# A change to a kernel

A Trainium2 kernel in raw Bass. Each change is traced through the code before it is run; then its result is given, and at the end why.

## The inputs

The reference program's inputs, by name, type and shape:

~~~text
x: float32 [2, 2048, 512]
cond_1024: float32 [2, 512]
L0_cond_W1: float32 [512, 512]
L0_cond_b1: float32 [512]
L0_cond_W2: float32 [512, 512]
L0_cond_b2: float32 [512]
L1_cond_W_z: float32 [512, 512]
L1_cond_U_z: float32 [512, 512]
L1_cond_C_z: float32 [512, 512]
L1_cond_b_z: float32 [512]
L1_cond_W_r: float32 [512, 512]
L1_cond_U_r: float32 [512, 512]
L1_cond_C_r: float32 [512, 512]
L1_cond_b_r: float32 [512]
L1_cond_W: float32 [512, 512]
L1_cond_U: float32 [512, 512]
L1_cond_C: float32 [512, 512]
L1_cond_b: float32 [512]
~~~

## The kernel

This version passes the check below. Lines that stand in the diff are not repeated here, as marked.

~~~python
from contextlib import ExitStack
import concourse.bass as bass
from concourse import mybir
ALU = mybir.AluOpType
ACT = mybir.ActivationFunctionType
# ... lines 6 to 16 stand in the diff
    K = D // P
    S = K * B
    HC = K // 2
    HS = S // 2
    TB = P // B
    NB = T // TB
# ... lines 23 to 33 stand in the diff
    with ExitStack() as ctx:
        def sb(name, shape, dt=F32):
            return ctx.enter_context(nc.sbuf_tensor(name, shape, dt))
        def psum(name):
            return ctx.enter_context(nc.psum_tensor(name, [P, 512], F32))
        ident = sb("ident", [P, P])
        w_in = sb("w_in", [P, GM, K, P])
        w_stage = sb("w_stage", [P, K, P])
        u_raw = sb("u_raw", [P, G, K, D])
        u_part = sb("u_part", [P, G, PARTS, K, D], F16)
        c_in = sb("c_in", [P, G, K, D])
        mlp_w = sb("mlp_w", [P, 2, K, D])
        mlp_wT = sb("mlp_wT", [P, 2, K, D])
        condT = sb("condT", [P, K, B])
        bias_in = sb("bias_in", [P, 5, K])
        mlp_pre = sb("mlp_pre", [P, 2, S])
        mlp_tanh = sb("mlp_tanh", [P, 2, S])
        mlp_sig = sb("mlp_sig", [P, 2, S])
        hidden = sb("hidden", [P, S])
        gate2 = sb("gate2", [P, S])
        v_raw = sb("v_raw", [P, G, S])
        v_bias = sb("v_bias", [P, GM, B])
        u_max = sb("u_max", [P, G])
        u_all = sb("u_all", [P, G])
        u_lim = sb("u_lim", [P, G])
        u_pow = sb("u_pow", [P, G])
# ... lines 60 to 66 stand in the diff
        xp = sb("xp", [P, GM, 2 * TB, 2, B])
# ... lines 68 to 114 stand in the diff
            xb = [x[bb].rearrange("(n t) d -> n t d", t=TB) for bb in range(B)]
            ob = [out[bb].rearrange("(n t) d -> n t d", t=TB) for bb in range(B)]
            def load_x(n):
                for bb in range(B):
                    sp.dma_start(x_tok[bb * TB:(bb + 1) * TB, :], xb[bb][n]).then_inc(s["x_in"], 16)
            def store_out(n):
                for bb in range(B):
                    sp.dma_start(ob[bb][n], o_tok[bb * TB:(bb + 1) * TB, :]).then_inc(s["out_st"], 16)
            for n, w in enumerate((W1, W2)):
                sp.dma_start(mlp_w[:, n], chunked(w)).then_inc(s["ld_mlp"], 16)
            for k in range(K):
                sp.dma_start(condT[:, k, :], cond[:, k * P:(k + 1) * P].rearrange("b p -> p b"),
                             allow_slow_non_contiguous=True).then_inc(s["ld_misc"], 16)
            for n, v in enumerate((b1, b2, b_r, b_z, b)):
                sp.dma_start(bias_in[:, n, :], v.rearrange("(c p) -> p c", p=P),
                             allow_slow_non_contiguous=True).then_inc(s["ld_misc"], 16)
            load_x(0)
            for n, w in enumerate(UG):
                sp.dma_start(u_raw[:, n], chunked(w)).then_inc(s["ld_u"], 16)
            for n, w in enumerate(WG):
                for m in range(K):
                    sp.dma_start(w_in[:, n * K + m], chunked(w)[:, :, m * P:(m + 1) * P]).then_inc(s["ld_w"], 16)
            for n, w in enumerate(CG):
                sp.dma_start(c_in[:, n], chunked(w)).then_inc(s["ld_c"], 16)
            sp.wait_ge(s["x_tr"], 1)
            load_x(1)
            sp.wait_ge(s["w_ok"], G)
            with sp.Fori(0, NB) as n:
                sp.wait_ge(s["x_tr"], sp.snap(n + 2))
                load_x(sp.snap((n + 2) % NB))
                with sp.Fori(0, GM) as i:
                    sp.wait_ge(s["proj_mm"], sp.snap(n * GM + i + 1))
                    sp.dma_start(w_stage[:, :, :], w_in[:, i]).then_inc(s["wst_in"], 16)
                sp.wait_ge(s["o_ev"], sp.snap(n + 1))
                store_out(sp.snap((n + (NB - 1)) % NB))
            sp.wait_ge(s["o_ev"], NB + 1)
            store_out(NB - 1)
            sp.wait_ge(s["x_in"], BYTES * (NB + 2))
            sp.wait_ge(s["out_st"], BYTES * (NB + 2))
        @block.gpsimd
        def _(pool):
            nc.gpsimd.memset(ident[:, :], 0.0).then_inc(s["ident_zero"], 1)
# ... lines 157 to 176 stand in the diff
        @block.tensor
        def _(pe):
            pe.wait_ge(s["ident_ok"], 1)
            for bank in ps_h:
                for q in range(4):
                    last = nc.tensor.matmul(bank[:, q * P:(q + 1) * P], ident[:, :], ident[:, :], start=(q == 0), stop=False,
                                            skip_group_check=True)
            last.then_inc(s["h_open"], 1)
            def transpose_block(bank, src):
                for c in range(K):
                    last = nc.tensor.transpose(bank[:, c * P:(c + 1) * P], src(c), ident[:, :])
                return last
            pe.wait_ge(s["ld_mlp"], 16 * 2)
            for n in range(2):
                for ki in range(K):
                    i = n * K + ki
                    if i >= 2:
                        pe.wait_ge(s["mlp_ev"], i - 1)
                    transpose_block((ps_x, ps_p)[i % 2],
                                    lambda c: mlp_w[:, n, c, ki * P:(ki + 1) * P]).then_inc(s["mlp_tr"], 1)
            pe.wait_ge(s["ld_misc"], 16 * (5 + K))
            pe.wait_ge(s["mlp_ev"], 2 * K)
            def small_product(bank, col, weight, rhs):
                for m in range(K):
                    for k in range(K):
# ... lines 202 to 210 stand in the diff
                return nc.tensor.matmul(bank[:, col:col + P], weight[:, k, :],
                                        y_next[:, k * B:(k + 1) * B, :].rearrange("p b t -> p (b t)"),
                                        start=(k == 0), stop=(k == K - 1))
# ... lines 214 to 233 stand in the diff
                end = (H_SLOT if g == H else SLOT) * m + WIDE
                to = bank[:, end - repeats * n * RUN:end].rearrange("p (r a c) -> p r a c", a=n, c=RUN)
                return nc.tensor.matmul(to[:, :, :, 0:run], u_part[:, g, part, k, gm * P:(gm + 1) * P],
                                        runs.unsqueeze(1).broadcast_to([P, repeats, n, run]),
                                        start=first and g != H, stop=False, skip_group_check=True)
# ... lines 239 to 245 stand in the diff
                    return last
                pe.wait_ge(s[src + "0"], t1)
                product(0, first, opens=True)
                product(1, first[:ahead], opens=True)
# ... lines 250 to 265 stand in the diff
                            pe.wait_ge(s["wst_in"], proj[0])
                            pe.wait_ge(s["y_ok"], proj[1])
                        if u < K:
                            last = projection(ps_p, 0, w_stage, u)
                        if u == K - 1:
                            last.then_inc(s["proj_mm"], 1)
                    if turn is not None and u == 0:
                        pe.wait_ge(s["x_in"], turn[0])
                        transpose_block(ps_x, lambda c: x_tok[:, c * P:(c + 1) * P]).then_inc(s["x_tr"], 1)
                    if turn is not None and u == 2:
# ... lines 276 to 282 stand in the diff
                steps(pe.snap(n * TB), TURN, turn=(pe.snap(n * BYTES + 2 * BYTES), nb))
                y_count = pe.snap(n * 2 + 4)
# ... lines 285 to 296 stand in the diff
            act.wait_ge(s["scale_ok"], 1)
            for g in range(G):
                A(u_part[:, g, 0], u_raw[:, g], ACT.Copy, scale=u_scale[:, g:g + 1]).then_inc(s["uhi"], 1)
            def seed(banks, g, at):
                if g == H:
# ... lines 302 to 324 stand in the diff
            def steps(t0, count, ring, turn=None, proj=None):
                for u in range(count):
                    t1 = act.snap(t0 + (u + 1))
                    if proj is not None and u == K:
                        act.wait_ge(s["proj_mm"], act.snap(proj[2] + 2))
                        store_projection(proj[0], proj[1], 0)
# ... lines 331 to 352 stand in the diff
                    if turn is not None and u in (1, 2):
                        act.wait_ge(s["o_sum"], act.snap(turn * 2 + (u - 2)))
                        A(y_cur[:, half[u - 1], :], y_next[:, half[u - 1], :], ACT.Copy).then_inc(s["y_copied"], 1)
                    if turn is not None and u == 3:
                        put_out(turn)
# ... lines 358 to 364 stand in the diff
                with act.Fori(0, GM) as i:
                    steps(act.snap(n * TB + i * BODY + TURN), BODY, act.snap((n % 2) * TB + i * BODY + TURN),
                          proj=(i, other, act.snap(n * GM + i)))
# ... lines 368 to 374 stand in the diff
            V = nc.vector
            for i in range(2 * K):
                dve.wait_ge(s["mlp_tr"], i + 1)
                V.tensor_copy(mlp_wT[:, i // K, i % K, :], (ps_x, ps_p)[i % 2][:, :]).then_inc(s["mlp_ev"], 1)
            dve.wait_ge(s["ld_misc"], 16 * (5 + K))
            def bcast(v):
                return v.unsqueeze(2).broadcast_to([P, K, B])
# ... lines 382 to 388 stand in the diff
                dve.wait_ge(s[nm + "_sig"], 1)
                if n == 0:
                    dve.wait_ge(s["mlp1_pre"], 1)
                    V.tensor_tensor(hidden[:, :], mlp_pre[:, 0, :], mlp_sig[:, 0, :], ALU.mult).then_inc(s["mlp1_h"], 1)
                else:
                    V.tensor_scalar(gate2[:, :], mlp_sig[:, 1, :], 2.0, None, ALU.add).then_inc(s["gate_ok"], 1)
            dve.wait_ge(s["ld_u"], 16 * G)
            for g in range(G):
                V.tensor_reduce(u_max[:, g:g + 1], u_raw[:, g].rearrange("p k n -> p (k n)"), AX_X, ALU.max,
                                apply_absolute_value=True).then_inc(s["umax_ok"], 1)
            mlp_layer(0)
            dve.wait_ge(s["uall_ok"], 1)
            V.tensor_scalar(u_lim[:, :], u_all[:, :], 1e-20, 1e20, ALU.max, ALU.min).then_inc(s["upow"], 1)
            dve.wait_ge(s["upow"], 1)
            V.tensor_scalar(u_pow[:, :].bitcast(I32), u_lim[:, :].bitcast(I32), EXP_MASK, None,
                            ALU.bitwise_and).then_inc(s["upow"], 1)
            dve.wait_ge(s["upow"], 2)
# ... lines 406 to 415 stand in the diff
            for g in range(G):
                wg = w_in[:, g * K:(g + 1) * K].rearrange("p m k n -> p (m k n)")
                V.tensor_scalar(wg, wg, pre_scale[:, g:g + 1], None, ALU.mult).then_inc(s["w_ok"], 1)
            mlp_layer(1)
            dve.wait_ge(s["gate_ok"], 1)
            def make_y(part, nb, n=None):
                dve.wait_ge(s["x_tr"], nb)
                if n is not None:
                    dve.wait_ge(s["y_copied"], dve.snap(n * 2 + (part + 1)))
                V.tensor_tensor(y_next[:, half[part], :], ps_x[:, :].rearrange("p (c t) -> p c t", t=TB)[:, half[part], :],
                                gate2[:, half[part]].unsqueeze(2).broadcast_to([P, HS, TB]), ALU.mult).then_inc(s["y_ok"], 1)
            for part in range(2):
                make_y(part, 1)
            for g in range(G):
                dve.wait_ge(s["uhi"], g + 1)
                flat = lambda a: a.rearrange("p k n -> p (k n)")
                V.scalar_tensor_tensor(flat(u_part[:, g, 1]), flat(u_raw[:, g]), u_scale[:, g:g + 1],
# ... lines 433 to 504 stand in the diff
            def steps(t0, count, turn=None):
                for u in range(count):
                    state(dve.snap(t0 + (u + 1)))
                    gates(dve.snap(t0 + (u + 2)))
                    if turn is not None and u < 2:
                        make_out(u, turn[0])
                    if turn is not None and u >= 2:
                        make_y(u - 2, turn[2], turn[1])
            gates(1)
            with dve.Fori(0, NB) as n:
                other = dve.snap(((n + 1) % 2) * TB)
                steps(dve.snap(n * TB), TURN, turn=(other, n, dve.snap(n + 2)))
                with dve.Fori(0, GM) as i:
                    steps(dve.snap(n * TB + i * BODY + TURN), BODY)
            dve.wait_ge(s["copied"], 1)
            for part in range(2):
                make_out(part, (NB - 1) % 2 * TB)
_INS = ["x", "cond_1024", "L0_cond_W1", "L0_cond_b1", "L0_cond_W2", "L0_cond_b2",
        "L1_cond_W_z", "L1_cond_U_z", "L1_cond_C_z", "L1_cond_b_z",
        "L1_cond_W_r", "L1_cond_U_r", "L1_cond_C_r", "L1_cond_b_r",
        "L1_cond_W", "L1_cond_U", "L1_cond_C", "L1_cond_b"]
def kernel(**inputs):
    import numpy as _np
    import concourse.bacc as _bacc
    from concourse import mybir as _mybir
    from concourse.bass_utils import run_bass_kernel_spmd as _run
    nc = _bacc.Bacc("TRN2", target_bir_lowering=False, num_devices=1)
    arrays, args = {}, []
    for name in _INS:
        a = _np.ascontiguousarray(inputs[name])
        arrays[f"in_{name}"] = a
        args.append(nc.dram_tensor(f"in_{name}", a.shape, _mybir.dt.from_np(a.dtype), kind="ExternalInput").ap())
    shape = inputs["x"].shape
    args.append(nc.dram_tensor("out_dram", shape, _mybir.dt.float32, kind="ExternalOutput").ap())
    gru_kernel(nc, *args)
    r = _run(nc, [arrays], core_ids=[0])
    return r.results[0]["out_dram"]
~~~

## The check

Each version is built for the chip and then run in the instruction-level simulator with its race detector on. The run must end, and the outputs must be finite and agree with the reference within bounds. A version can fail by a data race, a semaphore race, a deadlock, NaN or inf, wrong values, a read of memory that it has not written, or a refusal by the build. The simulator fills memory that was never written with NaN and refuses most reads of bytes that still belong to an earlier tile.

## Change 1, to the kernel above

~~~diff
--- before.py
+++ after.py
@@ -6,11 +6,13 @@
 F32 = mybir.dt.float32
 F16 = mybir.dt.float16
 I32 = mybir.dt.int32
-AX_X = mybir.AxisListType.X
+AX_X, AX_XY = mybir.AxisListType.X, mybir.AxisListType.XY
 RMAX = bass.bass_isa.ReduceOp.max
 P = 128
 R, Z, H = 0, 1, 2
-H_SCALE = 2.0 ** 13
+PART_SCALE = 2.0 ** 13
+H_SCALE = 4.0
+TINY, HUGE = 1e-20, 1e20
 EXP_MASK = 0x7F800000
 def gru_kernel(nc, x, cond, W1, b1, W2, b2, W_z, U_z, C_z, b_z, W_r, U_r, C_r, b_r, W, U, C, b, out):
     B, T, D = x.shape
@@ -23,11 +25,12 @@
     G = 3
     GM = G * K
     PARTS = 2
-    ADDENDS = (2 * PARTS + 1, 2 * PARTS + 1, PARTS)
-    STEP, RUN, WIDE = 3, 12, 48
+    STREAMS = (PARTS, PARTS, 1)
+    STEP, HIGH, LOW, RUN, WIDE = 7, 2, 6, 24, 48
+    AGAIN = LOW - HIGH
     SLOT = WIDE + RUN
     PITCH = HS * STEP + RUN - B * STEP
-    KEEP, NEW = 0, PARTS
+    KEEP, NEW = 0, 1
     BODY = TB // GM
     TURN = TB - GM * BODY
     assert BODY > K and TURN >= 3
@@ -60,7 +63,7 @@
         u_inv = sb("u_inv", [P, G])
         u_scale = sb("u_scale", [P, G])
         pre_scale = sb("pre_scale", [P, G])
-        tanh_scale = sb("tanh_scale", [P, G])
+        act_scale = sb("act_scale", [P, G])
         x_tok = sb("x_tok", [P, D])
         y_next = sb("y_next", [P, S, TB])
         y_cur = sb("y_cur", [P, S, TB])
@@ -68,47 +71,45 @@
         hist = sb("hist", [P, S, 2 * TB])
         oT = sb("oT", [P, S, TB])
         o_tok = sb("o_tok", [P, D])
-        r_scan = sb("r_scan", [P, S, STEP])
-        n_scan = sb("n_scan", [P, S, STEP])
-        h_cur, z_mul = r_scan[:, :, STEP - 1], n_scan[:, :, STEP - 1]
-        z_keep = r_scan[:, :, 1]
-        h_part = sb("h_part", [P, 2 * 2 * PARTS * PITCH + RUN], F16)
-        rh_part = sb("rh_part", [P, 2 * PARTS * PITCH + RUN], F16)
+        h_fac, z_fac = (sb(f"{n}_fac", [P, S, STEP]) for n in "hz")
+        r_term, k_term, n_term = (sb(f"{n}_term", [P, S, STEP]) for n in "rkn")
+        UP_H, UP_N = PART_SCALE / H_SCALE, PART_SCALE / 2
+        ROUND_H, ROUND_N = (1.5 * 2.0 ** 23 * bound / 2 ** 11 for bound in (H_SCALE, 2.0))
+        h_cur, z_two, z_keep, cand = h_fac[:, :, 1], z_fac[:, :, 1], k_term[:, :, 0], n_term[:, :, 0]
+        h_part = sb("h_part", [P, 2 * PARTS * PITCH + RUN], F16)
+        rh_part = sb("rh_part", [P, 2 * PITCH + RUN], F16)
         th_z = sb("th_z", [P, S])
         keep = sb("keep", [P, S])
         zn = sb("zn", [P, S])
-        ps_z, ps_x, ps_o, ps_p = (psum(f"ps_{n}") for n in ("z", "x", "o", "p"))
-        pair_r, pair_h = (ctx.enter_context(nc.psum_tensor(f"pair_{n}", [P, 2, 512], F32)) for n in "rh")
-        ps_r, ps_h = ([pair[:, hf, :] for hf in range(2)] for pair in (pair_r, pair_h))
+        h_inv = sb("h_inv", [P, S])
+        ps_x, ps_p = (psum(f"ps_{n}") for n in "xp")
+        pair_r, pair_z, pair_h = (ctx.enter_context(nc.psum_tensor(f"pair_{n}", [P, 2, 512], F32)) for n in "rzh")
+        ps_r, ps_z, ps_h = ([pair[:, hf, :] for hf in range(2)] for pair in (pair_r, pair_z, pair_h))
         SUM = 256
         H_SLOT, H_SUM = 256, 128
-        def cols(bank, g, m0, m1):
-            runs = bank[:, SLOT * m0:SLOT * m1].rearrange("p (m a c) -> p m a c", c=RUN, m=m1 - m0)
-            return runs[:, :, SLOT // RUN - ADDENDS[g]:, STEP - 1:STEP * B:STEP]
+        def addends(banks):
+            runs = banks[:, 0:SLOT * HC].rearrange("p (m a c) -> p m a c", c=RUN, m=HC)[:, :, :, 0:B * STEP]
+            return runs.rearrange("p m a (b c) -> p m b a c", c=STEP)[:, :, :, :, HIGH:LOW + 1:AGAIN]
         def candidate_cols(banks):
-            runs = banks.rearrange("p (m c) -> p m c", c=H_SLOT)[:, :, WIDE - PARTS * RUN:WIDE]
-            return runs.rearrange("p m (a c) -> p m a c", c=RUN)[:, :, :, STEP - 1:STEP * B:STEP]
+            runs = banks.rearrange("p (m c) -> p m c", c=H_SLOT)[:, :, WIDE - RUN:WIDE - RUN + B * STEP]
+            return runs.rearrange("p m (b c) -> p m c b", c=STEP)[:, :, HIGH:LOW + 1:AGAIN]
         names = ("ld_misc ld_mlp ld_u ld_c ld_w ident_zero ident_ok "
                  "mlp_tr mlp_ev mlp1_mm mlp1_pre mlp1_th mlp1_sig mlp1_h mlp2_mm mlp2_pre mlp2_th mlp2_sig gate_ok "
                  "v_mm v_raw_ok v_ok umax_ok uall_ok upow scale_ok uhi u_ok w_ok "
                  "x_in x_tr y_ok y_copied proj0_mm proj0_ok wst_in proj_mm xp_ok o_sum o_tr o_ev out_st "
-                 "seed0 h_open h0_ready r0_mm r1_mm z_mm z_keep h_ok h0_mm h1_mm r0_sum r1_sum z_sum h0_sum h1_sum r0_th r1_th z_th h0_th h1_th "
-                 "rhi0 rhi1 rh0 rh1 khi keep_ok nhi0 nhi1 hs0 hs1 copied scan_zero rh_zero")
+                 "seed0 seed_room h_open h0_ready r0_mm r1_mm z0_mm z1_mm keep0 keep1 h_ok h0_mm h1_mm r0_sum r1_sum z0_sum z1_sum h0_sum h1_sum r0_in r1_in z0_th z1_th n0_in n1_in "
+                 "rh0 rh1 z0_two z1_two keep_ok inv_ok hs0 hs1 copied cleared")
         s = {n: ctx.enter_context(nc.semaphore("s_" + n)) for n in names.split()}
         block = ctx.enter_context(nc.Block())
         chunked = lambda w: w.rearrange("(c p) n -> p c n", p=P)
         kb = lambda a: a.rearrange("p (k b) -> p k b", b=B)
         UG, WG, CG = (U_r, U_z, U), (W_r, W_z, W), (C_r, C_z, C)
         half = (slice(0, HS), slice(HS, S))
-        by_half = lambda a: a.rearrange("p (h s) -> p h s", h=2)
-        def part_of(parts, count, hf, part):
+        def part_of(parts, count, hf, part=0):
             at = (hf * count + part) * PITCH
             return parts[:, at:at + HS * STEP]
-        def place(parts, count, hf, part, step=STEP - 1):
-            return part_of(parts, count, hf, part).rearrange("p (s c) -> p s c", c=STEP)[:, :, step]
-        def keep_place():
-            both = h_part[:, 0:2 * 2 * PARTS * PITCH].rearrange("p (h a s c) -> p h a s c", h=2, a=2 * PARTS, c=STEP)
-            return both[:, :, KEEP, 0:HS, STEP - 1]
+        both = lambda t: t[:, :, 0:AGAIN + 1:AGAIN]
+        twice = lambda a: a.unsqueeze(2).broadcast_to([P, a.shape[1], 2])
         BYTES = 16 * B
         @block.sync
         def _(sp):
@@ -157,20 +158,20 @@
             pool.wait_ge(s["ident_zero"], 1)
             nc.gpsimd.affine_select(out=ident[:, :], in_=ident[:, :], compare_op=ALU.not_equal, fill=1.0,
                                     base=0, pattern=[[-1, P]], channel_multiplier=1).then_inc(s["ident_ok"], 1)
-            nc.gpsimd.memset(r_scan[:, :, :], 0.0)
-            nc.gpsimd.memset(n_scan[:, :, :], 0.0)
-            nc.gpsimd.memset(rh_part[:, :], 0.0).then_inc(s["rh_zero"], 1)
-            nc.gpsimd.memset(h_part[:, :], 0.0).then_inc(s["scan_zero"], 1)
-            pool.wait_ge(s["rh_zero"], 1)
-            for hf in range(2):
-                for step in range(STEP - 1):
-                    nc.gpsimd.memset(place(rh_part, PARTS, hf, 0, step), -1.0)
+            for t in (h_fac, z_fac, r_term, k_term, n_term):
+                nc.gpsimd.memset(t[:, :, :], 0.0).then_inc(s["cleared"], 1)
+            nc.gpsimd.memset(h_part[:, :], 0.0)
+            nc.gpsimd.memset(rh_part[:, :], 0.0)
             nc.gpsimd.memset(hist[:, :, TB:2 * TB], 0.0)
             nc.gpsimd.memset(y_cur[:, :, :], 0.0)
-            pool.wait_ge(s["scan_zero"], 1)
-            for hf in range(2):
-                nc.gpsimd.memset(place(h_part, 2 * PARTS, hf, KEEP, 0), -1.0)
-                nc.gpsimd.memset(place(h_part, 2 * PARTS, hf, NEW, 0), -1.0).then_inc(s[f"hs{hf}"], 1)
+            pool.wait_ge(s["cleared"], 5)
+            for t, up in ((h_fac, UP_H), (z_fac, UP_N)):
+                nc.gpsimd.memset(t[:, :, HIGH:LOW + 1:AGAIN], up)
+                nc.gpsimd.memset(t[:, :, HIGH + 1], -1.0 / up)
+            for t, rounding, up in ((r_term, ROUND_H, UP_H), (k_term, ROUND_H, UP_H), (n_term, ROUND_N, UP_N)):
+                nc.gpsimd.memset(t[:, :, 1], rounding)
+                last = nc.gpsimd.memset(t[:, :, HIGH], -rounding * up)
+            last.then_inc(s["r0_in"], 1)
             nc.gpsimd.memset(xp[:, :, :, :, :], 0.0).then_inc(s["h0_ready"], 1)
             pool.wait_ge(s["umax_ok"], G)
             nc.gpsimd.partition_all_reduce(u_all[:, :], u_max[:, :], P, RMAX).then_inc(s["uall_ok"], 1)
@@ -202,9 +203,9 @@
                         last = nc.tensor.matmul(bank[:, col + m * B:col + (m + 1) * B], weight[:, k, m * P:(m + 1) * P],
                                                 rhs[:, k, :], start=(k == 0), stop=(k == K - 1))
                 return last
-            small_product(ps_o, 0, mlp_wT[:, 0], condT).then_inc(s["mlp1_mm"], 1)
+            small_product(ps_z[1], 0, mlp_wT[:, 0], condT).then_inc(s["mlp1_mm"], 1)
             pe.wait_ge(s["mlp1_h"], 1)
-            small_product(ps_o, 0, mlp_wT[:, 1], kb(hidden[:, :])).then_inc(s["mlp2_mm"], 1)
+            small_product(ps_z[1], 0, mlp_wT[:, 1], kb(hidden[:, :])).then_inc(s["mlp2_mm"], 1)
             pe.wait_ge(s["x_in"], BYTES)
             transpose_block(ps_x, lambda c: x_tok[:, c * P:(c + 1) * P]).then_inc(s["x_tr"], 1)
             def projection(bank, col, weight, k):
@@ -214,20 +215,20 @@
             pe.wait_ge(s["w_ok"], G)
             pe.wait_ge(s["y_ok"], 2)
             pe.wait_ge(s["gate_ok"], 1)
-            for g, bank in enumerate((ps_x, ps_o, ps_p)):
+            for g, bank in enumerate((ps_x, ps_z[1], ps_p)):
                 for m in range(K):
                     for k in range(K):
                         last = projection(bank, m * P, w_in[:, g * K + m], k)
                 last.then_inc(s["proj0_mm"], 1)
             pe.wait_ge(s["ld_c"], 16 * G)
             for g in range(G):
-                last = small_product(ps_z, g * S, c_in[:, g], condT)
+                last = small_product(ps_z[0], g * S, c_in[:, g], condT)
             last.then_inc(s["v_mm"], 1)
             pe.wait_ge(s["u_ok"], G)
             pe.wait_ge(s["seed0"], G)
             pe.wait_ge(s["h0_ready"], 1)
             def tile(bank, m, g, gm, k, part, parts, first=False, closing=False):
-                n = ADDENDS[g] if g == H else ADDENDS[g] - 1
+                n = STREAMS[g]
                 at = k // HC * n * PITCH + k % HC * B * STEP
                 repeats, run = (1, B * STEP) if closing else (WIDE // (n * RUN), RUN)
                 runs = parts[:, at:at + n * PITCH].rearrange("p (a c) -> p a c", c=PITCH)[:, :, 0:run]
@@ -239,7 +240,7 @@
             def staggered(banks, g, parts, src, name, t1):
                 first, second = ([(m, k, part) for m in range(HC) for k in range(kh * HC, (kh + 1) * HC) for part in range(PARTS)]
                                  for kh in range(2))
-                ahead = 5 if g == R else 3
+                ahead = 7 if g == R else 2
                 def product(mh, tiles, opens=False, closes=False):
                     for n, (m, k, part) in enumerate(tiles):
                         last = tile(banks[mh], m, g, mh * HC + m, k, part, parts, opens and n == 0, closes and n == len(tiles) - 1)
@@ -250,16 +251,17 @@
                 pe.wait_ge(s[src + "1"], t1)
                 product(0, second, closes=True).then_inc(s[name + "0_mm"], 1)
                 product(1, first[ahead:] + second, closes=True).then_inc(s[name + "1_mm"], 1)
-            def update_gate():
-                tiles = [(m, k, part) for m in range(K) for k in range(K) for part in range(PARTS)]
+            def update_gate(hf):
+                tiles = [(m, k, part) for m in range(HC) for k in range(K) for part in range(PARTS)]
                 for n, (m, k, part) in enumerate(tiles):
-                    last = tile(ps_z, m, Z, m, k, part, h_part, n == 0, n == len(tiles) - 1)
-                last.then_inc(s["z_mm"], 1)
+                    last = tile(ps_z[hf], m, Z, hf * HC + m, k, part, h_part, n == 0, n == len(tiles) - 1)
+                last.then_inc(s[f"z{hf}_mm"], 1)
             def steps(t0, count, proj=None, turn=None):
                 for u in range(count):
                     t1 = pe.snap(t0 + (u + 1))
                     staggered(ps_r, R, h_part, "hs", "r", t1)
-                    update_gate()
+                    for hf in range(2):
+                        update_gate(hf)
                     staggered(ps_h, H, rh_part, "rh", "h", t1)
                     if proj is not None:
                         if u == 0:
@@ -276,7 +278,7 @@
                         put_out(turn[1])
             def put_out(nb):
                 pe.wait_ge(s["o_sum"], nb * 2 if isinstance(nb, int) else pe.snap(nb * 2))
-                transpose_block(ps_o, lambda c: oT[:, c * B:(c + 1) * B, :].rearrange("p b t -> p (b t)"))\
+                transpose_block(ps_p, lambda c: oT[:, c * B:(c + 1) * B, :].rearrange("p b t -> p (b t)"))\
                     .then_inc(s["o_tr"], 1)
             with nc.Fori(0, NB, engines=[mybir.EngineType.PE], hint_back_edge=True) as n:
                 nb = pe.snap(n + 1)
@@ -285,12 +287,13 @@
                 with pe.Fori(0, GM) as i:
                     steps(pe.snap(n * TB + i * BODY + TURN), BODY, proj=(pe.snap((n * GM + i + 1) * 16), y_count))
             staggered(ps_r, R, h_part, "hs", "r", T + 1)
-            update_gate()
+            update_gate(0)
             put_out(NB + 1)
         @block.scalar
         def _(act):
             A = nc.scalar.activation
             act.sem_inc(s["out_st"], BYTES)
+            nc.scalar.preload_act_table_set("sigmoid_and_others")
             for n, nm in enumerate(("mlp1", "mlp2")):
                 act.wait_ge(s[nm + "_pre"], 1)
                 A(mlp_tanh[:, n, :], mlp_pre[:, n, :], ACT.Tanh, scale=0.5).then_inc(s[nm + "_th"], 1)
@@ -302,23 +305,33 @@
                     return A(candidate_cols(banks.rearrange("p h c -> p (h c)")),
                              xp[:, g * K:(g + 1) * K, at].rearrange("p m a b -> p m a b"), ACT.Copy)
                 src = xp[:, g * K:(g + 1) * K, at, 0]
-                if g == Z:
-                    return A(cols(banks, Z, 0, K)[:, :, ADDENDS[Z] - 1, :], src, ACT.Copy)
                 to = banks[:, :, 0:SLOT * HC].rearrange("p h (m c) -> p h m c", c=SLOT)
-                return A(to[:, :, :, WIDE + STEP - 1:WIDE + STEP * B:STEP],
+                return A(to[:, :, :, WIDE + HIGH:WIDE + STEP * B:STEP],
                          src.rearrange("p (h m) b -> p h m b", h=2), ACT.Copy)
             act.wait_ge(s["h0_ready"], 1)
             act.wait_ge(s["proj0_ok"], 2 * G)
+            act.wait_ge(s["seed_room"], 2)
             act.wait_ge(s["h_open"], 1)
-            for g, banks in ((R, pair_r), (Z, ps_z), (H, pair_h)):
+            for g, banks in ((R, pair_r), (Z, pair_z), (H, pair_h)):
                 seed(banks, g, 0).then_inc(s["seed0"], 1)
-            scale_reg = [act.alloc_register(f"tanh_scale_{g}") for g in range(G)]
-            for g in range(G):
-                act.reg_load(scale_reg[g], tanh_scale[0:1, g:g + 1].bitcast(I32))
-            def tanh(to, bank, g, n, wait, t1, done):
-                act.wait_ge(s[wait], t1)
+            scale_reg = [act.alloc_register(f"act_scale_{g}") for g in range(G)]
+            for g in range(G):
+                act.reg_load(scale_reg[g], act_scale[0:1, g:g + 1].bitcast(I32))
+            def total_of(bank, g):
                 at = H_SUM if g == H else SUM
-                A(to, bank[:, at:at + n], ACT.Tanh, scale=scale_reg[g]).then_inc(s[done], 1)
+                return bank[:, at:at + HS]
+            def reset_gate(hf, t1):
+                act.wait_ge(s[f"r{hf}_sum"], t1)
+                A(both(r_term[:, half[hf]]), twice(total_of(ps_r[hf], R)), ACT.Sigmoid, scale=scale_reg[R]).then_inc(s[f"r{hf}_in"], 1)
+            def update_gate(hf, t1):
+                act.wait_ge(s[f"z{hf}_sum"], t1)
+                A(th_z[:, half[hf]], total_of(ps_z[hf], Z), ACT.Tanh, scale=scale_reg[Z]).then_inc(s[f"z{hf}_th"], 1)
+            def kept_share(hf, t1):
+                act.wait_ge(s[f"z{hf}_th"], t1)
+                A(both(k_term[:, half[hf]]), twice(th_z[:, half[hf]]), ACT.Copy, scale=-0.5, bias=0.5).then_inc(s[f"keep{hf}"], 1)
+            def candidate(hf, t1):
+                act.wait_ge(s[f"h{hf}_sum"], t1)
+                A(both(n_term[:, half[hf]]), twice(total_of(ps_h[hf], H)), ACT.Tanh, scale=scale_reg[H]).then_inc(s[f"n{hf}_in"], 1)
             def store_projection(i, ring, bb):
                 return A(xp[:, i, bass.ds(ring, TB), 0, bb], ps_p[:, bb * TB:(bb + 1) * TB], ACT.Identity,
                          bias=v_bias[:, i, bb:bb + 1])
@@ -331,22 +344,18 @@
                     prv = act.snap(ring + (u - 1) if u else (ring + (2 * TB - 1)) % (2 * TB))
                     nxt = act.snap(ring + (u + 1) if u < count - 1 else (ring + count) % (2 * TB))
                     for hf in range(2):
-                        tanh(r_scan[:, half[hf], 1], ps_r[hf], R, HS, f"r{hf}_sum", t1, f"r{hf}_th")
+                        reset_gate(hf, t1)
                     A(hist[:, :, bass.ds(prv, 1)], h_cur.unsqueeze(2), ACT.Copy)
                     if proj is not None and u == K:
                         store_projection(proj[0], proj[1], 1).then_inc(s["xp_ok"], 1)
-                    tanh(th_z[:, :], ps_z, Z, S, "z_sum", t1, "z_th")
-                    storing = proj is not None and u % BODY == K
-                    if not storing:
-                        seed(pair_r, R, nxt)
-                    act.wait_ge(s["z_th"], t1)
-                    A(z_keep, th_z[:, :], ACT.Copy, scale=-0.5, bias=0.5).then_inc(s["z_keep"], 1)
-                    A(z_mul, th_z[:, :], ACT.Copy, scale=H_SCALE / 2, bias=H_SCALE / 2)
-                    if storing:
-                        seed(pair_r, R, nxt)
-                    tanh(n_scan[:, half[0], 1], ps_h[0], H, HS, "h0_sum", t1, "h0_th")
-                    seed(ps_z, Z, nxt)
-                    tanh(n_scan[:, half[1], 1], ps_h[1], H, HS, "h1_sum", t1, "h1_th")
+                    update_gate(0, t1)
+                    seed(pair_r, R, nxt)
+                    kept_share(0, t1)
+                    update_gate(1, t1)
+                    kept_share(1, t1)
+                    candidate(0, t1)
+                    seed(pair_z, Z, nxt)
+                    candidate(1, t1)
                     if proj is not None and u == K:
                         act.wait_ge(s["xp_ok"], act.snap(proj[2] + 1))
                     seed(pair_h, H, nxt)
@@ -358,7 +367,7 @@
             def put_out(nb):
                 act.wait_ge(s["o_tr"], nb)
                 act.wait_ge(s["out_st"], nb * BYTES if isinstance(nb, int) else act.snap(nb * BYTES))
-                A(o_tok[:, :], ps_o[:, :], ACT.Copy).then_inc(s["o_ev"], 1)
+                A(o_tok[:, :], ps_p[:, :], ACT.Copy).then_inc(s["o_ev"], 1)
             with act.Fori(0, NB) as n:
                 other = act.snap(((n + 1) % 2) * TB)
                 steps(act.snap(n * TB), TURN, act.snap((n % 2) * TB), act.snap(n + 1))
@@ -368,7 +377,7 @@
             act.wait_ge(s["h_ok"], T)
             A(hist[:, :, (T - 1) % (2 * TB)], h_cur, ACT.Copy).then_inc(s["copied"], 1)
             for hf in range(2):
-                tanh(r_scan[:, half[hf], 1], ps_r[hf], R, HS, f"r{hf}_sum", T + 1, f"r{hf}_th")
+                reset_gate(hf, T + 1)
             put_out(NB + 1)
         @block.vector
         def _(dve):
@@ -382,7 +391,7 @@
             def mlp_layer(n):
                 nm = ("mlp1", "mlp2")[n]
                 dve.wait_ge(s[nm + "_mm"], 1)
-                V.tensor_tensor(kb(mlp_pre[:, n, :]), kb(ps_o[:, 0:S]), bcast(bias_in[:, n, :]),
+                V.tensor_tensor(kb(mlp_pre[:, n, :]), kb(ps_z[1][:, 0:S]), bcast(bias_in[:, n, :]),
                                 ALU.add).then_inc(s[nm + "_pre"], 1)
                 dve.wait_ge(s[nm + "_th"], 1)
                 V.tensor_scalar(mlp_sig[:, n, :], mlp_tanh[:, n, :], 0.5, 0.5, ALU.mult, ALU.add).then_inc(s[nm + "_sig"], 1)
@@ -406,10 +415,10 @@
             V.tensor_scalar(u_inv[:, :].bitcast(I32), u_pow[:, :].bitcast(I32), EXP_MASK, None,
                             ALU.bitwise_xor).then_inc(s["upow"], 1)
             for g in range(G):
-                V.tensor_scalar(tanh_scale[:, g:g + 1], u_pow[:, g:g + 1], 2.0 ** -28, None, ALU.mult)
+                V.tensor_scalar(act_scale[:, g:g + 1], u_pow[:, g:g + 1], 2.0 ** (-28 if g == Z else -27), None, ALU.mult)
             dve.wait_ge(s["upow"], 3)
             for g in range(G):
-                V.tensor_scalar(pre_scale[:, g:g + 1], u_inv[:, g:g + 1], 2.0 ** (27 if g == H else 26), None, ALU.mult)
+                V.tensor_scalar(pre_scale[:, g:g + 1], u_inv[:, g:g + 1], 2.0 ** 26, None, ALU.mult)
             V.tensor_scalar(u_scale[:, :], u_inv[:, :], 2.0 ** 13, None, ALU.mult).then_inc(s["scale_ok"], 1)
             dve.wait_ge(s["ld_w"], 16 * GM)
             dve.wait_ge(s["scale_ok"], 1)
@@ -433,72 +442,83 @@
                                        flat(u_part[:, g, 0]), ALU.mult, ALU.subtract).then_inc(s["u_ok"], 1)
             dve.wait_ge(s["v_mm"], 1)
             for g in range(G):
-                last = V.tensor_tensor(kb(v_raw[:, g, :]), kb(ps_z[:, g * S:(g + 1) * S]), bcast(bias_in[:, 2 + g, :]), ALU.add)
+                last = V.tensor_tensor(kb(v_raw[:, g, :]), kb(ps_z[0][:, g * S:(g + 1) * S]), bcast(bias_in[:, 2 + g, :]), ALU.add)
             last.then_inc(s["v_raw_ok"], 1)
             dve.wait_ge(s["v_raw_ok"], 1)
             for g in range(G):
                 last = V.tensor_scalar(v_bias[:, g * K:(g + 1) * K, :], kb(v_raw[:, g, :]), pre_scale[:, g:g + 1], None, ALU.mult)
             last.then_inc(s["v_ok"], 1)
             dve.wait_ge(s["v_ok"], 1)
-            for g, bank in enumerate((ps_x, ps_o, ps_p)):
+            for g, bank in enumerate((ps_x, ps_z[1], ps_p)):
                 dve.wait_ge(s["proj0_mm"], g + 1)
                 src = bank[:, :].rearrange("p (m b t) -> p m t b", b=B, t=TB)
                 for bb in range(B):
                     V.tensor_tensor(xp[:, g * K:(g + 1) * K, 0:TB, 0, bb], src[:, :, :, bb],
                                     v_bias[:, g * K:(g + 1) * K, bb:bb + 1].broadcast_to([P, K, TB]),
                                     ALU.add).then_inc(s["proj0_ok"], 1)
+            dve.wait_ge(s["proj0_ok"], 2 * G)
+            for banks in (pair_r, pair_z):
+                V.memset(banks[:, :, 0:SLOT * HC].rearrange("p h (m c) -> p h m c", c=SLOT)[:, :, :, WIDE:SLOT],
+                         0.0).then_inc(s["seed_room"], 1)
             dve.wait_ge(s["h0_ready"], 1)
             dve.sem_inc(s["proj_mm"], 1)
-            def total(bank, g, m, done):
-                return V.tensor_reduce(bank[:, SUM:SUM + m * B].rearrange("p (m b) -> p m b", b=B),
-                                       cols(bank, g, 0, m).rearrange("p m a b -> p m b a"), AX_X, ALU.add).then_inc(s[done], 1)
+            def total(banks, hf, name):
+                V.tensor_reduce(banks[hf][:, SUM:SUM + HS].rearrange("p (m b) -> p m b", b=B),
+                                addends(banks[hf]), AX_XY, ALU.add).then_inc(s[f"{name}{hf}_sum"], 1)
             def candidate_total(hf):
                 V.tensor_reduce(ps_h[hf][:, H_SUM:H_SUM + HS].rearrange("p (m b) -> p m b", b=B),
                                 candidate_cols(ps_h[hf]).rearrange("p m a b -> p m b a"), AX_X, ALU.add).then_inc(s[f"h{hf}_sum"], 1)
-            def low(parts, count, hi, hf, factors):
-                return V.tensor_tensor_scan(part_of(parts, count, hf, hi + 1), factors[:, half[hf]].rearrange("p s c -> p (s c)"),
-                                     part_of(parts, count, hf, hi), 0.0, ALU.mult, ALU.subtract)
+            def both_parts(to, hf, factors, terms):
+                return V.tensor_tensor_scan(to, factors[:, half[hf]].rearrange("p s c -> p (s c)"),
+                                            terms[:, half[hf]].rearrange("p s c -> p (s c)"), 0.0, ALU.mult, ALU.add)
             def gates(t1):
-                def gated_high(hf):
-                    dve.wait_ge(s[f"r{hf}_th"], t1)
-                    V.scalar_tensor_tensor(place(rh_part, PARTS, hf, 0), r_scan[:, half[hf], 1], 1.0,
-                                           h_cur[:, half[hf]], ALU.add, ALU.mult).then_inc(s[f"rhi{hf}"], 1)
-                def gated_low(hf):
-                    dve.wait_ge(s[f"rhi{hf}"], t1)
-                    low(rh_part, PARTS, 0, hf, r_scan).then_inc(s[f"rh{hf}"], 1)
                 for hf in range(2):
                     dve.wait_ge(s[f"r{hf}_mm"], t1)
-                    total(ps_r[hf], R, HC, f"r{hf}_sum")
-                for hf in range(2):
-                    gated_high(hf)
-                    gated_low(hf)
-                dve.wait_ge(s["z_mm"], t1)
-                total(ps_z, Z, K, "z_sum")
+                    total(ps_r, hf, "r")
+                def gated(hf):
+                    dve.wait_ge(s[f"r{hf}_in"], t1 if hf else (t1 * 2 if isinstance(t1, int) else dve.snap(t1 * 2)))
+                    both_parts(part_of(rh_part, 1, hf), hf, h_fac, r_term).then_inc(s[f"rh{hf}"], 1)
+                gated(0)
+                dve.wait_ge(s["z0_mm"], t1)
+                total(ps_z, 0, "z")
+                gated(1)
             def state(t1):
+                def z_twice(hf):
+                    dve.wait_ge(s[f"z{hf}_th"], t1)
+                    V.tensor_scalar(z_fac[:, half[hf], 1:AGAIN + 2:AGAIN], twice(th_z[:, half[hf]]), 1.0, TINY,
+                                    ALU.add, ALU.add).then_inc(s[f"z{hf}_two"], 1)
+                def z_inverse(hf):
+                    dve.wait_ge(s[f"z{hf}_two"], t1)
+                    V.reciprocal(z_fac[:, half[hf], AGAIN], z_two[:, half[hf]]).then_inc(s[f"n{hf}_in"], 1)
+                def kept(hf):
+                    dve.wait_ge(s[f"keep{hf}"], t1)
+                    both_parts(part_of(h_part, PARTS, hf, KEEP), hf, h_fac, k_term)
+                def new(hf):
+                    dve.wait_ge(s[f"n{hf}_in"], t2)
+                    both_parts(part_of(h_part, PARTS, hf, NEW), hf, z_fac, n_term).then_inc(s[f"hs{hf}"], 1)
+                t2 = dve.snap(t1 * 2)
+                dve.wait_ge(s["z1_mm"], t1)
+                total(ps_z, 1, "z")
+                z_twice(0)
                 dve.wait_ge(s["h0_mm"], t1)
                 candidate_total(0)
-                dve.wait_ge(s["z_keep"], t1)
-                V.tensor_tensor(keep_place(), by_half(z_keep), by_half(h_cur), ALU.mult).then_inc(s["khi"], 1)
-                def keep_low(hf):
-                    dve.wait_ge(s["khi"], t1)
-                    low(h_part, 2 * PARTS, KEEP, hf, r_scan)
-                def new_high(hf):
-                    dve.wait_ge(s[f"h{hf}_th"], t1)
-                    V.tensor_tensor(place(h_part, 2 * PARTS, hf, NEW), z_mul[:, half[hf]],
-                                    n_scan[:, half[hf], 1], ALU.mult).then_inc(s[f"nhi{hf}"], 1)
-                def new_low(hf):
-                    dve.wait_ge(s[f"nhi{hf}"], t1)
-                    low(h_part, 2 * PARTS, NEW, hf, n_scan).then_inc(s[f"hs{hf}"], 1)
+                z_twice(1)
+                z_inverse(0)
+                kept(0)
                 dve.wait_ge(s["h1_mm"], t1)
                 candidate_total(1)
-                for hf in range(2):
-                    new_high(hf)
-                    keep_low(hf)
-                    new_low(hf)
-                V.tensor_tensor(zn[:, :], z_mul, n_scan[:, :, 1], ALU.mult)
-                V.tensor_tensor(keep[:, :], z_keep, h_cur, ALU.mult).then_inc(s["keep_ok"], 1)
+                new(0)
+                z_inverse(1)
+                kept(1)
+                new(1)
+                V.tensor_tensor(keep[:, :], z_keep, h_cur, ALU.mult)
+                V.scalar_tensor_tensor(zn[:, :], z_two, H_SCALE / 2, cand, ALU.mult, ALU.mult).then_inc(s["keep_ok"], 1)
                 dve.wait_ge(s["keep_ok"], t1)
-                V.tensor_tensor(h_cur, keep[:, :], zn[:, :], ALU.add).then_inc(s["h_ok"], 1)
+                V.tensor_tensor(h_fac[:, :, 1:AGAIN + 2:AGAIN], twice(keep[:, :]), twice(zn[:, :]), ALU.add).then_inc(s["h_ok"], 1)
+                dve.wait_ge(s["h_ok"], t1)
+                V.reciprocal(h_inv[:, :], h_cur).then_inc(s["inv_ok"], 1)
+                dve.wait_ge(s["inv_ok"], t1)
+                V.tensor_scalar(h_fac[:, :, AGAIN], h_inv[:, :], HUGE, -HUGE, ALU.min, ALU.max).then_inc(s["r0_in"], 1)
             def make_out(part, ring):
                 V.scalar_tensor_tensor(oT[:, half[part], :], hist[:, half[part], bass.ds(ring, TB)], 1.0 / H_SCALE,
                                        y_cur[:, half[part], :], ALU.mult, ALU.add).then_inc(s["o_sum"], 1)
~~~

### Trace

1. Hunks in diff order.
 - Constants: H_SCALE 2^13 to 4, STREAMS (2,2,1), STEP 7, HIGH 2, LOW 6, RUN 24, NEW 1.
 - Tensors: `act_scale`, `h_fac`, `z_fac`, `r_term`, `k_term`, `n_term`, larger `h_part` and `rh_part`, `h_inv`. `ps_o` is dropped and `pair_z` takes two banks.
 - Semaphore list: `z0_mm`, `keep0`, `r0_in`, `n0_in`, `seed_room`, `cleared`, `inv_ok` and others are new. `scan_zero`, `rh_zero`, `khi` and others leave.
 - Pool: clears and constants for the scan operands; `r0_in` incremented.
 - PE: small products and projections to `ps_z[1]` and `ps_z[0]`; the update gate by halves; output transposes to `ps_p`.
 - ACT: table preload, new seeds, Sigmoid and Tanh into the term tensors.
 - DVE: seed-slot memset, XY reductions, seven-step scans, reciprocals, new counts.

2. Sizes. Four 128-column blocks fill a 512-column bank, so K=4, and the two-batch split gives B=2, S=8, HS=4, HC=2, TB=64, GM=12, BODY=5, TURN=4. PITCH is 28+24-14=38. `h_part` holds 4*38+24=176 columns; the largest slice in `tile` ends at 76+14+76=166. `rh_part` holds 100, and the largest slice ends at 38+14+38=90. Both fit. PSUM is `ps_x`, `ps_p` and three pairs, eight banks exactly.

3. Does the seven-step scan give the right parts? Factors are 0, h, up, -1/up, 1/h, h, up; terms are r, ROUND, -ROUND*up, 0, r, 0, 0. The states are r, rh+ROUND, up*high, -high, r-high/h, low, up*low. Columns 2 and 6 hold high and low. ROUND_H is 24576, inside fp16. Scales: `UP_H` times 4h and `UP_N` times 2zc both give 8192, and times 2^13 this matches `pre_scale` at 2^26. The arithmetic closes.

4. Are the PSUM addends all written? R and Z products cover columns 0..47 of each 72-column slot. `V.memset(... WIDE:SLOT)` clears the last run; the seed then writes columns 50 and 57, and 54 and 61 stay zero. `act.wait_ge(s["seed_room"], 2)` orders the memset ahead of the seed. This closes for R and Z. In H, the opening matmuls against `ident` wrote every column of the bank, and the seed refreshes columns 26, 33, 30 and 37 of each slot before accumulation.

5. Is `ps_p` safe now that it also receives the output transposes? ACT reads it in `put_out` at turn u=3. The next projection into it follows the H product of the first BODY step, which needs `rh` from that step, which needs `reset_gate` behind `put_out` on ACT's queue. The Trainium skill gives ScalarE a strict FIFO queue. The bank's users are ordered.

6. `r0_in`. `gated(0)` waits for 2*t1. For t=1 the increments are Pool's `last.then_inc(s["r0_in"], 1)` and ACT's `reset_gate(0, 1)`, total 2. For t=2: Pool 1, DVE 1, ACT 2, total 4. At T+1: 1+T+(T+1)=2T+2. ACT cannot run ahead, because `r0_sum` for the next step follows this wait on DVE. For `n0_in` the pair is `z_inverse(0)` and `candidate(0)`, waited at 2*t1. Each count is consistent if it is reached.

7. `hs0` and `hs1`. PE waits for them in `staggered`: `pe.wait_ge(s[src + "0"], t1)` and later `pe.wait_ge(s[src + "1"], t1)`, with src "hs" for R. For n=0, u=0: `steps(pe.snap(n * TB), ...)` gives t0=0 and t1=1, so PE needs hs0 >= 1 before its first R product. Who makes that first increment?

8. Before the change, Pool did: `nc.gpsimd.memset(place(h_part, 2 * PARTS, hf, NEW, 0), -1.0).then_inc(s[f"hs{hf}"], 1)`. The count seen by step t was then 1 from Pool plus t-1 from the DVE state updates, which is t. The change removes this loop. The replacing Pool lines increment `cleared` five times and `r0_in` once; none names `hs`. The memset of `h_part` carries no increment.

9. Remaining increments of `hs`: only `new(hf)` in DVE `state`, `both_parts(...NEW...).then_inc(s[f"hs{hf}"], 1)`. The bare increments elsewhere are `act.sem_inc(s["out_st"], BYTES)` and `dve.sem_inc(s["proj_mm"], 1)`; neither touches it. The ranges marked as standing in the diff are covered by its hunks, so no unseen line supplies it.

10. Can DVE reach `new(0)` without PE's first R product? DVE calls `gates(1)` before its loop, and this begins with `dve.wait_ge(s["r0_mm"], t1)` at 1. `r0_mm` is incremented only by `product(0, second, closes=True)` in `staggered`, which is behind PE's wait for hs0 >= 1. So PE waits for DVE and DVE waits for PE. ACT stands at `reset_gate(0, 1)` on `r0_sum` >= 1, also from DVE. SP waits for `x_tr` or `proj_mm` from PE. Nobody advances.

11. Could a shifted count be intended? For step t the R product must follow t-1 state updates, so a first wait at 0 or one extra increment is needed. `staggered` keeps `t1` for both `hs` and `rh`. For `rh` this fits, since `gates(t)` adds one before the H product of step t. For `hs` it leaves the count one short at every step.

12. Weighing. The scan arithmetic, bank sharing and new paired counts close. The removed initial increments of `hs0` and `hs1` do not, and the resulting cycle PE, `hs0`, DVE, `r0_mm`, PE is met at step 1 on every schedule. No data race or NaN source was found in the setup ahead of it. The forecast is a hang in the first recurrent step.

Verdict before the run: it deadlocks (chance of passing: 4 in 100).

### Result

The version deadlocked.

~~~text
DeadlockException: Deadlock detected!
simulate(): machine quiescent with 47 timeline(s) still parked — deadlock:
  core 0 I-1437: parked on SemWait { wait: SyncWait { sync_type: semaphore, id: 155, ant_name: Some("s_r0_sum"), wait_mode: sem_ge_reg, wait_value: None, wait_reg: Some("Activation_tmp_1434") }, receive_overhead_ns: 8 }
  core 0 I-2027: parked on SemWait { wait: SyncWait { sync_type: semaphore, id: 146, ant_name: Some("s_r0_mm"), wait_mode: sem_ge_imm, wait_value: Some(1), wait_reg: None }, receive_overhead_ns: 7 }
  core 0 I-2509: parked on SemWait { wait: SyncWait { sync_type: semaphore, id: 96, ant_name: Some("barrier_Pool_Activation_PE_DVE_SP_gather"), wait_mode: sem_ge_imm, wait_value: Some(4), wait_reg: None }, receive_overhead_ns: 8 }
  core 0 I-2512: parked on SemWait { wait: SyncWait { sync_type: semaphore, id: 130, ant_name: Some("s_x_tr"), wait_mode: sem_ge_reg, wait_value: None, wait_reg: Some("SP_tmp_92") }, receive_overhead_ns: 0 }
[cut]
~~~

## Trying a fix

Steps 7 to 10 already found this fault. The message's wait on s_r0_mm for 1 is DVE in `gates(1)`; the one on s_r0_sum is ACT behind it, and SP's s_x_tr wait also depends on PE. The cut text presumably holds PE's wait for `hs0`.

~~~diff
--- before.py
+++ after.py
@@ -161,6 +161,6 @@
             for t in (h_fac, z_fac, r_term, k_term, n_term):
                 nc.gpsimd.memset(t[:, :, :], 0.0).then_inc(s["cleared"], 1)
-            nc.gpsimd.memset(h_part[:, :], 0.0)
-            nc.gpsimd.memset(rh_part[:, :], 0.0)
+            nc.gpsimd.memset(h_part[:, :], 0.0).then_inc(s["hs0"], 1)
+            nc.gpsimd.memset(rh_part[:, :], 0.0).then_inc(s["hs1"], 1)
             nc.gpsimd.memset(hist[:, :, TB:2 * TB], 0.0)
             nc.gpsimd.memset(y_cur[:, :, :], 0.0)
~~~

Both counts become 1 from Pool plus t-1 from DVE, so PE starts step 1 only after `h_part` is cleared. The second increment sits on the following Pool memset, and PE reaches its `hs1` wait after `hs0`. DVE adds to either only after `r0_mm`, behind both waits, so no semaphore race is expected. What remains is the recurrence that never ran: reciprocals, term tensors, rounding and bank reuse. The counts recheck, so passing is likely. Chance of passing: 85 in 100.

The patched version passed the check.

The pass confirms that the missing first increments were the fault and that no second one stood behind them in this check; the patched version was not run on a chip. The patch cures the fault: the `hs0` count also orders the cleared `h_part` before PE's first read. It gives up no part of the change and adds no wait. Step 11 names the other possible mend, a wait on `hs` that asks for one less; it was not run.

## Why change 1 failed

The deciding rule comes from the code: a wait hangs when its value exceeds the sum of the increments that can come before it. Before the change, the Pool loop over `hf` supplied the first count of each `hs` semaphore once `h_part` was prepared. A chip would hang too, since the Trainium skill's page "Debugging Trainium Hangs" lists unsatisfiable semaphore waits as a cause of hangs.

The trace in hindsight. The forecast of a hang was right, and steps 7 to 10 decided it.

The recounts hold: 176 and 166, 100 and 90, ROUND_H 24576, and 2T+2 for `r0_in`.

Step 3 did not test the later 1/h update, `V.reciprocal(h_inv[:, :], h_cur)` with its `HUGE` clamp. The failing version never reached it, because the hang comes before the first state update. The patched version ran it and passed, along with the bank sharing of step 5 and the paired counts of step 6.

To carry over. When a change rewrites an initialisation block, list each semaphore increment that the deleted lines carried and recount the consumer's first wait. A wait at `t1` = 1 ahead of the loop's own producer needs an increment from setup, or a value one lower with the setup's writes ordered some other way.
